# A change to a kernel

A Trainium2 kernel in raw Bass. Each change is traced through the code before it is run; then its result is given, and at the end why.

## The inputs

From the reference program:

~~~python
kernel_name = 'mk_audio_tower_d1_tok_audfeat512_r4_428c8b'
~~~

The reference program's inputs, by name, type and shape:

~~~text
x: float32 [16, 512, 128]
L0_tok_W0: float32 [128, 1024]
L0_tok_b0: float32 [128]
L0_tok_pos0: float32 [1, 127, 128]
L0_tok_W1: float32 [128, 2048]
L0_tok_b1: float32 [128]
L0_tok_pos1: float32 [1, 63, 128]
L0_tok_W2: float32 [128, 4096]
L0_tok_b2: float32 [128]
L0_tok_pos2: float32 [1, 31, 128]
L0_tok_scale_emb: float32 [3, 128]
L0_attn_w_qkv: float32 [384, 128]
L0_attn_w_agg: float32 [128, 128]
L0_attn_b_agg: float32 [128]
L0_ffn_expert_weights: float32 [1024, 2]
L0_ffn_expert_indices: int32 [1024, 2]
L0_ffn_w1: float32 [8, 128, 512]
L0_ffn_w2: float32 [8, 512, 128]
~~~

## The kernel

This version passes the check below. Parts that the changes do not touch are left out, as marked.

~~~python
from contextlib import ExitStack
import concourse.bass as bass
from concourse import mybir
F32 = mybir.dt.float32
F32R = mybir.dt.float32r
I32 = mybir.dt.int32
U32 = mybir.dt.uint32
ALU = mybir.AluOpType
ACT = mybir.ActivationFunctionType
AX_X = mybir.AxisListType.X
P = 128
BATCH, CTX = 16, 512
PATCHES = (8, 16, 32)
N_SCALE = tuple((CTX - p) // (p // 2) + 1 for p in PATCHES)
N_AT = (0, N_SCALE[0], N_SCALE[0] + N_SCALE[1])
N = sum(N_SCALE)
N0, N1 = P, N - P
NE = N + 1
TAPS = sum(PATCHES)
TAP_AT = (0, PATCHES[0], PATCHES[0] + PATCHES[1])
R4 = 4
GROUP = 4
HEADS, DH = 8, 16
HALF = HEADS // 2
EPS = 1e-5
T_FFN, TOP_K, EXPERTS, FFN = 1024, 2, 8, 512
TJ = T_FFN // P
COLS = TJ * TOP_K
FC = FFN // P
N_TILES = T_FFN * TOP_K // P + EXPERTS - 1
TILE_N = (N0, N1)
G_PREP, G_LAST = BATCH // GROUP - 2, BATCH // GROUP - 1
PART = 3
ROUND = 2 * PART
ROUNDS = -(-N_TILES // ROUND)
EXPERT_SLOT = G_PREP * GROUP + 2
def tiles_of(n, lo, hi):
    if n is None or not 0 <= n < ROUNDS:
        return range(0)
    return range(n * ROUND + lo, min(n * ROUND + hi, N_TILES))
def part_tiles(n, h):
    return tiles_of(n, h * PART, (h + 1) * PART)
FFN_BATCHES = -(-T_FFN // N)
H1M_AFTER = FFN_BATCHES + FFN_BATCHES % 2
WT_PARTS = ((0, 8), (8, 24), (24, 40), (40, 56))
C_IDENT, C_TRI, C_ONES, C_IOTA, C_THR, C_LT, C_TILE = 0, P, 2 * P, 3 * P, 4 * P, 5 * P, 5 * P + 64
C_KONE = C_TILE + N_TILES * EXPERTS
C_SEL = C_KONE + 1
C_END = C_SEL + 16 * P
MAX_ROW = 48
def build(nc, x, wt, pos, bias, wqkv, wagg, bagg, consts, ew, ei, w1, w2, out):
    with ExitStack() as ctx:
        def sb(name, shape, dt=F32):
            return ctx.enter_context(nc.sbuf_tensor(name, shape, dt))
        def sem(name):
            return ctx.enter_context(nc.semaphore(name))
        x_sb = sb("x_sb", [P, BATCH, R4, CTX // R4])
        wt_sb = sb("wt_sb", [P, TAPS, P])
        bias_sb = sb("bias_sb", [P, 6])
        comb = sb("comb", [P, N])
        wqkv_sb = sb("wqkv_sb", [P, 3 * P])
        wagg_sb = sb("wagg_sb", [P, P])
        bagg_sb = sb("bagg_sb", [P, P])
        c_sb = sb("c_sb", [P, C_SEL])
        sel_r = sb("sel_r", [P, 4, 4, P], F32R)
# ... lines 66 to 80 left out
        v_aug = sb("v_aug", [P, 2, 2, HEADS, 32])
        q_st = sb("q_st", [P, HALF, NE], F32R)
        k_st = sb("k_st", [P, HALF, NE], F32R)
        nmax = sb("nmax", [P, 2, HALF, P], F32R)
        probs = sb("probs", [P, 2, 2, 2, 2, NE])
        o_raw = sb("o_raw", [P, 2, N])
        rden = sb("rden", [P, 2, HEADS])
        o_sb = sb("o_sb", [P, 2, P])
        o_T = sb("o_T", [P, N])
        h1 = sb("h1", [P, 2, 2, P])
        w1_sb = sb("w1_sb", [P, EXPERTS, FFN])
        w2_sb = sb("w2_sb", [P, EXPERTS, FC, P])
        ew_sb = sb("ew_sb", [P, TJ, TOP_K])
        ei_sb = sb("ei_sb", [P, TJ, TOP_K], I32)
        ei_f = sb("ei_f", [P, COLS])
        onehot = sb("onehot", [P, COLS, EXPERTS])
        before = sb("before", [P, COLS + 1, EXPERTS])
        rank = sb("rank", [P, COLS, EXPERTS])
        cmp_t = sb("cmp_t", [P, EXPERTS, 16])
        tiles_e = sb("tiles_e", [P, EXPERTS])
        lt_t = sb("lt_t", [P, EXPERTS, EXPERTS])
        base_e = sb("base_e", [P, EXPERTS])
        end_e = sb("end_e", [P, EXPERTS])
        base_s = sb("base_s", [P, EXPERTS])
        slot_f = sb("slot_f", [P, COLS])
        slot_u = sb("slot_u", [P, COLS], U32)
        te_t = sb("te_t", [P, N_TILES, EXPERTS])
        te_f = sb("te_f", [P, N_TILES])
        te_i = sb("te_i", [P, N_TILES], I32)
# ... lines 110 to 116 left out
        zs = sb("zs", [P, ROUND, P])
        zsT = sb("zsT", [P, ROUND, P])
# ... lines 119 to 122 left out
        sel_sb = g_sb[:].rearrange("p c d -> p (c d)")[:, 0:C_END - C_SEL]
        tok_ps = ctx.enter_context(nc.psum_tensor("tok_ps", [P, 2, 512], F32))
        s_ps = ctx.enter_context(nc.psum_tensor("s_ps", [P, 4, 512], F32))
        m_ps = ctx.enter_context(nc.psum_tensor("m_ps", [P, 2, 512], F32))
        z_dram = nc.dram_tensor("z_slots", (N_TILES * P, P), F32, kind="Internal").ap()
        y_dram = nc.dram_tensor("y_slots", (N_TILES * P, P), F32, kind="Internal").ap()
        ident = c_sb[:, C_IDENT:C_IDENT + P]
        out_rows = out.rearrange("b n d -> (b n) d")
        consts_in, sel_in, small_in = sem("consts_in"), sem("sel_in"), sem("small_in")
        idx_in, ew_in = sem("idx_in"), sem("ew_in")
        x_in = [sem(f"x_in{g}") for g in range(BATCH // GROUP)]
        wt_in = [sem(f"wt_in{s}") for s in range(len(WT_PARTS))]
        w1_in, w2_in = sem("w1_in"), sem("w2_in")
        zero_set, z_cleared = sem("zero_set"), sem("z_cleared")
        pads_set, psum_set = sem("pads_set"), sem("psum_set")
        consts_r = sem("consts_r")
        comb_step, comb_ready = sem("comb_step"), sem("comb_ready")
        tok_done, hT_ready = sem("tok_done"), sem("hT_ready")
# ... lines 141 to 155 left out
        route = sem("route")
        onehot_ready, counted = sem("onehot_ready"), sem("counted")
        routed = sem("routed")
# ... lines 159 to 161 left out
        zs_in = [sem(f"zs_in{h}") for h in range(2)]
        zs_turned, zsT_ready = sem("zs_turned"), sem("zsT_ready")
        w1_ready, hid_done, hidT_ready = sem("w1_ready"), sem("hid_done"), sem("hidT_ready")
        y_done, y_ready = sem("y_done"), sem("y_ready")
        y_out = [sem(f"y_out{h}") for h in range(2)]
        gathered = [sem(f"gathered{i}") for i in range(COLS // 4)]
        combined = sem("combined")
        final_out = sem("final_out")
        block = ctx.enter_context(nc.Block())
        @block.sync
        def _(sp):
            def load_x(g):
                gs = slice(GROUP * g, GROUP * (g + 1))
                sp.dma_start(x_sb[:, gs], x[:, gs]).then_inc(x_in[g], 16)
            def load_wt(n):
                lo, hi = WT_PARTS[n]
                sp.dma_start(wt_sb[:, lo:hi], wt[:, lo:hi]).then_inc(wt_in[n], 16)
            load_wt(0)
            load_x(0)
            load_wt(1)
            load_wt(2)
            load_wt(3)
            load_x(1)
            load_x(2)
            load_x(3)
            sp.dma_start(w1_sb[:], w1.rearrange("e h f -> h e f")).then_inc(w1_in, 16)
            sp.dma_start(w2_sb[:], w2.rearrange("e (c p) d -> p e c d", p=P)).then_inc(w2_in, 16)
            sp.wait_ge(zero_set, 1)
            sp.dma_start(z_dram.rearrange("(i p) d -> p i d", p=P),
                         zero[:].unsqueeze(1).to_broadcast([P, N_TILES, P])).then_inc(z_cleared, 16)
            def store_h1(b, par):
                to = out[b] if isinstance(b, int) else out[bass.ds(b, 1)].squeeze(0)
                sp.wait_ge(h1_ready, b + 1)
                sp.dma_start(to[0:N0, :], h1[:, par, 0, :]).then_inc(stored, 16)
                sp.dma_start(to[N0:N, :], h1[0:N1, par, 1, :]).then_inc(stored, 16)
                sp.wait_ge(stored, b * 32 + 32)
                sp.sem_inc(h1_free, 1)
            with sp.Fori(0, H1M_AFTER // 2) as i:
                for par in range(2):
                    store_h1(i * 2 + par, par)
            sp.wait_ge(stored, 32 * FFN_BATCHES)
            sp.dma_start(h1m[:], out_rows[0:T_FFN].rearrange("(j p) d -> p j d", p=P)).then_inc(h1m_in, 16)
            def rows(dram, tiles):
                return dram[tiles[0] * P:(tiles[-1] + 1) * P, :].rearrange("(i p) d -> p i d", p=P)
            def load_zs(n):
                for h in range(2):
                    tiles = part_tiles(n, h)
                    if n:
                        sp.wait_ge(zs_turned, 2 * n - 1 + h)
                    sp.dma_start(zs[:, h * PART:h * PART + len(tiles), :],
                                 rows(z_dram, tiles)).then_inc(zs_in[h], 16)
            def store_y(n):
                for h in range(2):
                    tiles = part_tiles(n, h)
                    sp.wait_ge(y_ready, 2 * n + h + 1)
                    sp.dma_start(rows(y_dram, tiles), y_sb[:, h * PART:h * PART + len(tiles), :]).then_inc(y_out[h], 16)
            for b in range(H1M_AFTER, EXPERT_SLOT):
                if b == EXPERT_SLOT - 1:
# ... lines 220 to 229 left out
            for b in range(EXPERT_SLOT + ROUNDS + 1, BATCH):
                store_h1(b, b % 2)
            sp.wait_ge(combined, COLS)
            sp.dma_start(out_rows[0:T_FFN].rearrange("(j p) d -> p j d", p=P), h1m[:]).then_inc(final_out, 16)
            sp.wait_ge(final_out, 16)
        @block.gpsimd
        def _(pool):
# ... lines 237 to 244 left out
            g.memset(v_aug[:], 0.0).then_inc(pads_set, 1)
            pool.wait_ge(pads_set, 1)
            g.memset(v_aug[:, :, :, :, DH:DH + 1], 1.0).then_inc(pads_set, 1)
            def stage1(b, par):
                pool.wait_ge(mv_ready, b * 2 + 2)
                g.tensor_tensor(var_eps[:], mv[:, :, 1], eps_t[:, 0:2], ALU.add).then_inc(eps_added, 1)
                pool.wait_ge(eps_added, b + 1)
                g.tensor_tensor(rstd[:], var_eps[:], mhalf_t[:, 0:2], ALU.pow).then_inc(rstd_ready, 1)
                pool.wait_ge(h_ready, b + 1)
                g.tensor_tensor(hb[:, par], h_sb[:], bagg_sb[:].unsqueeze(1).to_broadcast([P, 2, P]),
                                ALU.add).then_inc(hb_ready, 1)
            pool.wait_ge(small_in, 16 * 5)
            with pool.Fori(0, G_PREP * GROUP // 2) as i:
                for par in range(2):
                    stage1(i * 2 + par, par)
            def scatter(c):
                pool.wait_ge(z2_ready, c // TOP_K + 1)
                g.indirect_dma_start(
                    z_dram, bass.IndirectOffsetOnAxis(ap=slot_u[:, c:c + 1], axis=0),
                    z2[:, c // TOP_K, :], None).then_inc(scattered, 16)
            def gather(c):
                g.indirect_dma_start(
                    g_sb[:, c, :], None, y_dram,
                    bass.IndirectOffsetOnAxis(ap=slot_u[:, c:c + 1], axis=0)).then_inc(gathered[c // 4], 16)
            def fetch_w1(n, h):
                for i in part_tiles(n, h):
                    e = pool.value_load(te_i[0:1, i:i + 1], min_val=0, max_val=EXPERTS - 1)
                    if n:
                        pool.wait_ge(hid_done, i - ROUND + 1)
                    g.tensor_copy(w1_now[:, i % ROUND, :],
                                  w1_sb[:, bass.ds(e, 1), :].rearrange("p a f -> p (a f)")).then_inc(w1_ready, 1)
            first = G_PREP * GROUP
            stage1(first, 0)
            stage1(first + 1, 1)
            pool.wait_ge(mv2_ready, TJ)
            g.tensor_tensor(var_eps2[:], mv2[:, :, 1], eps_t[:], ALU.add).then_inc(eps2_added, 1)
            pool.wait_ge(eps2_added, 1)
            g.tensor_tensor(rstd2[:], var_eps2[:], mhalf_t[:], ALU.pow).then_inc(rstd2_ready, 1)
            pool.wait_ge(routed, 1)
            pool.wait_ge(z_cleared, 16)
            for c in range(COLS // 2):
                scatter(c)
# ... lines 287 to 304 left out
        def _(act):
            s = nc.scalar
            def stage1_head(b, first=False):
                if not first:
                    act.wait_ge(hb_ready, b)
                act.wait_ge(h_turned, b + 1)
                s.copy(h_sb[:], m_ps[:, 0, 0:2 * P].rearrange("p (t d) -> p t d", t=2)).then_inc(h_ready, 1)
            def stage1_zT(b):
                act.wait_ge(z_turned, b + 1)
                s.copy(zT[:], m_ps[:, 1, 0:N]).then_inc(zT_ready, 1)
            def stage1_hi(b):
                act.wait_ge(qk_done, b + 1)
                s.copy(qk_hi[:, :, 0:N], m_ps[:, 0, 0:2 * N].rearrange("p (w n) -> p w n", w=2)).then_inc(hi_ready, 1)
            def stage1_v(b, par):
                act.wait_ge(v_done, b + 1)
                s.copy(v_aug[:, par, :, :, 0:DH],
                       m_ps[:, 1, 0:2 * P].rearrange("p (t h d) -> p t h d", t=2, h=HEADS)).then_inc(v_ready, 1)
            def stage1_k(b):
                for f in range(2):
                    act.wait_ge(stacked, b * 2 + (f + 1))
                    s.activation(k_st[:, 2 * f:2 * f + 2, :].rearrange("p j n -> p (j n)"),
                                 s_ps[:, 2 * f + 1, 0:2 * NE], ACT.Identity,
                                 bias=c_sb[:, C_KONE:C_KONE + 1]).then_inc(k_st_ready, 1)
            def exps(b, t, f):
                n = TILE_N[t]
                act.wait_ge(s2_done, b * 4 + (2 * t + f + 1))
                s.activation(probs[0:n, t, f].rearrange("p r j n -> p r (j n)"),
                             s_ps[0:n, 2 * f:2 * f + 2, 0:2 * NE], ACT.Exp,
                             scale=DH ** -0.5).then_inc(probs_ready, 1)
            def stage2_oraw(b):
                act.wait_ge(pv_done, b + 1)
                s.copy(o_raw[:], m_ps[:, 0, 0:2 * N].rearrange("p (r n) -> p r n", r=2)).then_inc(o_raw_ready, 1)
            def stage2_oT(b):
                act.wait_ge(on_turned, b + 1)
                s.copy(o_T[:], m_ps[:, 0, 0:N]).then_inc(oT_ready, 1)
            def slot(b, par, n=None):
                stage1_head(b + 1)
                exps(b, 0, 0)
# ... lines 343 to 354 left out
            def gelus(n, lo, hi):
                for i in tiles_of(n, lo, hi):
                    act.wait_ge(hid_done, i + 1)
                    s.activation(hidT[:, i % ROUND].rearrange("p c s -> p (c s)"), tok_ps[:, i % 2, :],
                                 ACT.Gelu).then_inc(hidT_ready, 1)
            act.dma_start(ei_sb[:], ei.rearrange("(j p) k -> p j k", p=P)).then_inc(idx_in, 16)
            act.dma_start(c_sb[:, 0:C_SEL], consts[:, 0:C_SEL]).then_inc(consts_in, 16)
            for dst, src in ((comb, pos), (bias_sb, bias), (wqkv_sb, wqkv), (wagg_sb, wagg), (bagg_sb, bagg)):
                act.dma_start(dst[:], src).then_inc(small_in, 16)
            act.dma_start(sel_sb, consts[:, C_SEL:C_END]).then_inc(sel_in, 16)
            act.dma_start(ew_sb[:], ew.rearrange("(j p) k -> p j k", p=P)).then_inc(ew_in, 16)
            act.wait_ge(pads_set, 2)
            act.wait_ge(consts_in, 16)
            stage1_head(0, True)
            stage1_zT(0)
            stage1_hi(0)
            stage1_k(0)
            stage1_v(0, 0)
            with act.Fori(0, G_PREP) as g:
# ... lines 374 to 382 left out
        @block.vector
        def _(dve):
            v = nc.vector
            v.memset(m_ps[:], 0.0).then_inc(psum_set, 1)
            dve.wait_ge(consts_in, 16)
            v.tensor_copy(ident_r[:], ident).then_inc(consts_r, 1)
            steps = [0]
            def link(ins):
                steps[0] += 1
                ins.then_inc(route, 1)
                dve.wait_ge(route, steps[0])
            dve.wait_ge(idx_in, 16)
            link(v.tensor_copy(ei_f[:], ei_sb[:].rearrange("p j k -> p (j k)")))
            v.tensor_tensor(onehot[:], ei_f[:].unsqueeze(2).to_broadcast([P, COLS, EXPERTS]),
                            c_sb[:, C_IOTA:C_IOTA + P].rearrange("p (c e) -> p c e", e=EXPERTS),
                            ALU.is_equal).then_inc(onehot_ready, 1)
            link(v.memset(before[:, 0, :], 0.0))
            dve.wait_ge(counted, 2)
            for c in range(COLS):
                link(v.tensor_tensor(before[:, c + 1, :], before[:, c, :],
# ... lines 403 to 417 left out
            link(v.tensor_copy(slot_u[:], slot_f[:]))
            link(v.tensor_tensor(te_t[:], end_e[:].unsqueeze(1).to_broadcast([P, N_TILES, EXPERTS]),
                                 c_sb[:, C_TILE:C_TILE + N_TILES * EXPERTS].rearrange("p (i e) -> p i e", e=EXPERTS),
                                 ALU.is_le))
            link(v.tensor_reduce(te_f[:], te_t[:], AX_X, ALU.add))
            v.tensor_scalar(te_i[:], te_f[:], float(EXPERTS - 1), None, ALU.min).then_inc(routed, 1)
            dve.wait_ge(sel_in, 16)
            v.tensor_copy(sel_r[:].rearrange("p a j m -> p (a j m)"),
                          sel_sb).then_inc(consts_r, 1)
            dve.wait_ge(small_in, 16 * 5)
            for i in range(3):
                v.tensor_scalar(comb[:, N_AT[i]:N_AT[i] + N_SCALE[i]], comb[:, N_AT[i]:N_AT[i] + N_SCALE[i]],
                                bias_sb[:, i:i + 1], bias_sb[:, 3 + i:4 + i], ALU.add, ALU.add).then_inc(comb_ready, 1)
            dve.wait_ge(comb_ready, 3)
            def hT_evac(g):
                dve.wait_ge(tok_done, g * 3 + 3)
                for i, src in enumerate((tok_ps[:, 0, 0:GROUP * N_SCALE[0]],
                                         tok_ps[:, 1, 0:GROUP * N_SCALE[1]],
                                         tok_ps[:, 1, GROUP * N_SCALE[1]:GROUP * (N_SCALE[1] + N_SCALE[2])])):
                    a, n = N_AT[i], N_SCALE[i]
                    v.tensor_tensor(hT[:, :, a:a + n], src.rearrange("p (b n) -> p b n", b=GROUP),
                                    comb[:, a:a + n].unsqueeze(1).to_broadcast([P, GROUP, n]),
                                    ALU.add).then_inc(hT_ready, 1)
            def stage1_stats(b):
                dve.wait_ge(h_ready, b + 1)
                for t in range(2):
                    v.bn_stats(stats[:, t, :], h_sb[:, t, :]).then_inc(stats_ready, 1)
                dve.wait_ge(stats_ready, b * 2 + 2)
                v.tensor_copy(counts[:], stats[:, :, 0])
                for t in range(2):
                    v.bn_aggr(mv[:, t, :], stats[:, t, :]).then_inc(mv_ready, 1)
            def stage1_z(b):
                dve.wait_ge(rstd_ready, b + 1)
                for t in range(2):
                    v.tensor_scalar(z_sb[:, t, :], h_sb[:, t, :], mv[:, t, 0:1], rstd[:, t:t + 1],
                                    ALU.subtract, ALU.mult).then_inc(z_ready, 1)
            def stage1_lo(b):
                dve.wait_ge(hi_ready, b + 1)
                v.tensor_tensor(qk_lo[:, :, 0:N], m_ps[:, 0, 0:2 * N].rearrange("p (w n) -> p w n", w=2),
                                qk_hi[:, :, 0:N].bitcast(F32), ALU.subtract).then_inc(lo_ready, 1)
            def stage1_max(b, t):
                n = TILE_N[t]
                for f in range(2):
                    dve.wait_ge(s1_done, b * 4 + (2 * t + f + 1))
                    dst = nmax[0:n, t, 2 * f:2 * f + 2, :].rearrange("p j (r m) -> p r j m", r=2)[:, :, :, MAX_ROW]
                    src = s_ps[0:n, 2 * f:2 * f + 2, 0:2 * NE].rearrange("p r (j n) -> p r j n", j=2)[:, :, :, 0:N]
                    v.tensor_reduce(dst, src, AX_X, ALU.max, negate=True).then_inc(max_ready, 1)
            def stage1_q(b):
                for f in range(2):
                    dve.wait_ge(stacked, b * 2 + (f + 1))
                    v.tensor_copy(q_st[:, 2 * f:2 * f + 2, :].rearrange("p j n -> p (j n)"),
                                  s_ps[:, 2 * f, 0:2 * NE]).then_inc(q_st_ready, 1)
            def stage2_shift(b):
                for f in range(2):
                    dve.wait_ge(max_placed, b * 2 + (f + 1))
                    qv = q_st[:, 2 * f:2 * f + 2, :].rearrange("p j n -> p (j n)")
                    v.tensor_tensor(qv, s_ps[:, 2 * f, 0:2 * NE], qv.bitcast(F32), ALU.add).then_inc(q_shifted, 1)
            def stage2_norm(b):
                dve.wait_ge(o_turned, b + 1)
                for t in range(2):
                    n = TILE_N[t]
                    o = m_ps[0:n, 1, 256 * t:256 * (t + 1)].rearrange("p (h e) -> p h e", e=32)
                    v.reciprocal(rden[0:n, t, :], o[:, :, DH]).then_inc(rden_ready, 1)
                dve.wait_ge(rden_ready, b * 2 + 2)
                for t in range(2):
                    n = TILE_N[t]
                    o = m_ps[0:n, 1, 256 * t:256 * (t + 1)].rearrange("p (h e) -> p h e", e=32)
                    v.tensor_tensor(o_sb[0:n, t, :].rearrange("p (h d) -> p h d", d=DH), o[:, :, 0:DH],
                                    rden[0:n, t, :].unsqueeze(2).to_broadcast([n, HEADS, DH]),
                                    ALU.mult).then_inc(o_ready, 1)
            def stage2_h1(b, par):
                dve.wait_ge(agg_done, b + 1)
                dve.wait_ge(hb_ready, b + 1)
                dve.wait_ge(h1_free, b + 1)
                v.tensor_tensor(h1[:, par], m_ps[:, 1, 0:2 * P].rearrange("p (t d) -> p t d", t=2),
                                hb[:, par], ALU.add).then_inc(h1_ready, 1)
            def slot(b, par, j, g=None, n=-2, prepare=False):
                stage1_stats(b + 1)
# ... lines 496 to 503 left out
                    prepare_z()
                if 0 < n <= ROUNDS:
                    y_evac(n - 1, 1)
                if n == 0:
                    hT_evac(g + 1)
                if 0 <= n < ROUNDS:
                    zsT_evac(n)
                stage1_q(b + 1)
                stage1_max(b + 1, 0)
                stage2_norm(b)
                stage1_max(b + 1, 1)
                if j == GROUP - 2 and g is not None and n != 0:
                    hT_evac(g + 1)
                stage2_h1(b, par)
            def prepare_stats():
                dve.wait_ge(h1m_in, 16)
                for i in range(TJ):
                    v.bn_stats(stats2[:, i, :], h1m[:, i, :]).then_inc(stats2_ready, 1)
                for i in range(TJ):
                    dve.wait_ge(stats2_ready, i + 1)
                    v.bn_aggr(mv2[:, i, :], stats2[:, i, :]).then_inc(mv2_ready, 1)
            def prepare_z():
                dve.wait_ge(rstd2_ready, 1)
                for i in range(TJ):
                    v.tensor_scalar(z2[:, i, :], h1m[:, i, :], mv2[:, i, 0:1], rstd2[:, i:i + 1],
                                    ALU.subtract, ALU.mult).then_inc(z2_ready, 1)
            def combine(cols):
                for c in cols:
                    i, k = c // TOP_K, c % TOP_K
                    dve.wait_ge(gathered[c // 4], 64)
                    dve.wait_ge(ew_in, 16)
                    if k:
                        dve.wait_ge(combined, c)
                    v.scalar_tensor_tensor(out=h1m[:, i, :], in0=g_sb[:, c, :], scalar=ew_sb[:, i, k:k + 1],
                                           in1=h1m[:, i, :], op0=ALU.mult, op1=ALU.add).then_inc(combined, 1)
            def zsT_evac(n):
                for h in range(2):
                    tiles = part_tiles(n, h)
                    dve.wait_ge(zs_turned, 2 * n + h + 1)
                    v.tensor_copy(zsT[:, h * PART:h * PART + len(tiles), :].rearrange("p i s -> p (i s)"),
                                  tok_ps[:, h, 0:len(tiles) * P]).then_inc(zsT_ready, 1)
            def y_evac(n, h):
                tiles = part_tiles(n, h)
                dve.wait_ge(y_done, 2 * n + h + 1)
                if n:
                    dve.wait_ge(y_out[h], n * 16)
                v.tensor_copy(y_sb[:, h * PART:h * PART + len(tiles), :].rearrange("p i d -> p (i d)"),
                              tok_ps[:, h, 0:len(tiles) * P]).then_inc(y_ready, 1)
            hT_evac(0)
            stage1_stats(0)
            stage1_z(0)
            stage1_lo(0)
            stage1_q(0)
            stage1_max(0, 0)
            stage1_max(0, 1)
            with dve.Fori(0, G_PREP) as g:
                for j in range(GROUP):
# ... lines 561 to 568 left out
            stage2_h1(BATCH - 1, 1)
        @block.tensor
        def _(pe):
            def tok(g, lo, hi):
                for c in range(lo, hi):
                    i = 0 if c < TAP_AT[1] else 1 if c < TAP_AT[2] else 2
                    t = c - TAP_AT[i]
                    st = PATCHES[i] // 2 // R4
                    q0, n = t // R4, N_SCALE[i]
                    xs = x_sb[:, bass.ds(g * GROUP, GROUP), t % R4, q0:q0 + (n - 1) * st + 1:st]
                    o0 = 0 if i < 2 else GROUP * N_SCALE[1]
                    dst = tok_ps[:, min(i, 1), o0:o0 + GROUP * n].rearrange("p (b n) -> p b n", b=GROUP)
                    mm = pe.matmul(dst, wt_sb[:, c, :], xs, start=(t == 0), stop=(t == PATCHES[i] - 1))
                    if t == PATCHES[i] - 1:
                        mm.then_inc(tok_done, 1)
            def h_turn(j):
                pe.transpose(m_ps[:, 0, 0:P], hT[:, j, 0:N0], ident)
                pe.transpose(m_ps[0:N1, 0, P:2 * P], hT[:, j, N0:N], ident).then_inc(h_turned, 1)
            def z_turn(b):
                pe.wait_ge(z_ready, b * 2 + 2)
                pe.transpose(m_ps[:, 1, 0:N0], z_sb[:, 0, :], ident)
                pe.transpose(m_ps[:, 1, N0:N], z_sb[0:N1, 1, :], ident[0:N1, 0:N1]).then_inc(z_turned, 1)
            def project(b):
                pe.wait_ge(zT_ready, b + 1)
                for w in range(2):
                    mm = pe.matmul(m_ps[:, 0, w * N:(w + 1) * N], wqkv_sb[:, w * P:(w + 1) * P], zT[:],
                                   start=True, stop=True)
                mm.then_inc(qk_done, 1)
                pe.matmul(m_ps[:, 1, 0:P], zT[:, 0:N0], wqkv_sb[:, 2 * P:3 * P], start=True, stop=True)
                pe.matmul(m_ps[0:N1, 1, P:2 * P], zT[:, N0:N], wqkv_sb[:, 2 * P:3 * P],
                          start=True, stop=True).then_inc(v_done, 1)
            def stack(b, first=False):
                pe.wait_ge(lo_ready, b + 1)
                for f in range(2):
                    if not first:
                        pe.wait_ge(probs_ready, b * 4 + (f - 1))
                    for w in range(2):
                        for jj in range(2):
                            j = 2 * f + jj
                            dst = s_ps[:, 2 * f + w, jj * NE:(jj + 1) * NE]
                            pe.matmul(dst, sel_r[:, 2 * w, j, :], qk_hi[:, w, :], start=True, stop=False)
                            mm = pe.matmul(dst, sel_r[:, 2 * w + 1, j, :], qk_lo[:, w, :], start=False, stop=True)
                    mm.then_inc(stacked, 1)
            def scores(a, bb, t, f, done):
                n = TILE_N[t]
# ... lines 614 to 620 left out
            def s1(b, t, f):
                if t == 0:
                    pe.wait_ge(q_st_ready, b * 2 + (f + 1))
                    pe.wait_ge(k_st_ready, b * 2 + (f + 1))
                else:
                    pe.wait_ge(max_ready, b * 4 + (f + 1))
                scores(q_st, k_st, t, f, s1_done)
            def place_max(b, f):
                pe.wait_ge(max_ready, b * 4 + (3 + f))
                for jj in range(2):
                    for t in range(2):
                        n = TILE_N[t]
                        w = P if t == 0 else NE - P
                        o = jj * NE + P * t
                        mm = pe.matmul(s_ps[:, 2 * f, o:o + w], nmax[0:n, t, 2 * f + jj, :], ident_r[0:n, 0:w],
                                       start=True, stop=True)
                mm.then_inc(max_placed, 1)
            def s2(b, t, f):
                if t == 0:
                    pe.wait_ge(q_shifted, b * 2 + (f + 1))
                else:
                    pe.wait_ge(probs_ready, b * 4 + (f + 1))
                scores(k_st, q_st, t, f, s2_done)
            def pv(b, par, r, last=False):
                if r == 0:
                    pe.wait_ge(probs_ready, b * 4 + 4)
                    if not last:
                        pe.wait_ge(lo_ready, b + 2)
                for t in range(2):
                    n = TILE_N[t]
                    for j in range(HALF):
                        mm = pe.matmul(m_ps[32 * j:32 * j + 32, 0, r * N:(r + 1) * N],
                                       v_aug[0:n, par, t, HALF * r + j, :],
                                       probs[0:n, t, j // 2, r, j % 2, 0:N],
                                       start=(t == 0), stop=(t == 1))
                if r == 1:
                    mm.then_inc(pv_done, 1)
            def o_turn(b):
                pe.wait_ge(o_raw_ready, b + 1)
                for t in range(2):
                    n = TILE_N[t]
                    for r in range(2):
                        mm = pe.transpose(m_ps[0:n, 1, 256 * t + P * r:256 * t + P * (r + 1)],
                                          o_raw[:, r, P * t:P * t + n], ident)
                mm.then_inc(o_turned, 1)
            def on_turn(b):
                pe.wait_ge(o_ready, b * 2 + 2)
                pe.transpose(m_ps[:, 0, 0:N0], o_sb[:, 0, :], ident)
                pe.transpose(m_ps[:, 0, N0:N], o_sb[0:N1, 1, :], ident[0:N1, 0:N1]).then_inc(on_turned, 1)
            def aggregate(b):
                pe.wait_ge(oT_ready, b + 1)
                pe.matmul(m_ps[:, 1, 0:P], o_T[:, 0:N0], wagg_sb[:], start=True, stop=True)
                pe.matmul(m_ps[0:N1, 1, P:2 * P], o_T[:, N0:N], wagg_sb[:], start=True,
                          stop=True).then_inc(agg_done, 1)
            def weight(c):
                return 4 if c < TAP_AT[1] else 2 if c < TAP_AT[2] else 1
            SHARE = (0, 5, 12, 28, TAPS)
            FILL = (4, 2, 2, 2, 2, 4, 2, 2, 2, 1)
            FILL_FIRST = (5, 2, 2, 2, 2, 4, 0, 0, 0, 0)
            pe.wait_ge(x_in[0], 16)
            for n, (lo, hi) in enumerate(WT_PARTS):
                pe.wait_ge(wt_in[n], 16)
                tok(0, lo, hi)
                if n == 0:
                    pe.wait_ge(consts_in, 16)
                    pe.wait_ge(onehot_ready, 1)
                    oh = onehot[:].rearrange("p c e -> p (c e)")
                    for bank, c in enumerate((C_TRI, C_ONES)):
                        pe.matmul(s_ps[:, bank, 0:P], c_sb[:, c:c + P], oh, start=True,
                                  stop=True).then_inc(counted, 1)
            pe.wait_ge(psum_set, 1)
            pe.wait_ge(hT_ready, 3)
            h_turn(0)
            pe.wait_ge(x_in[1], 16)
            tok(1, SHARE[0], SHARE[1])
            z_turn(0)
            pe.wait_ge(small_in, 16 * 5)
            project(0)
            pe.wait_ge(consts_r, 2)
            pe.wait_ge(routed, 1)
            stack(0, first=True)
            for t in range(2):
                for f in range(2):
                    s1(0, t, f)
            for q in x_in[1:]:
                pe.wait_ge(q, 16)
            def zs_turn(n):
                for h in range(2):
                    if n:
                        pe.wait_ge(y_ready, 2 * n - 1 + h)
                    pe.wait_ge(zs_in[h], 16 * (n + 1))
                    for k, i in enumerate(part_tiles(n, h)):
                        mm = pe.transpose(tok_ps[:, h, k * P:(k + 1) * P], zs[:, i % ROUND, :], ident)
                    mm.then_inc(zs_turned, 1)
            def hidden(n, lo, hi):
                for i in tiles_of(n, lo, hi):
                    if i % ROUND < 2:
                        pe.wait_ge(zsT_ready, 2 * n + 2)
                    else:
                        pe.wait_ge(hidT_ready, i - 1)
                    pe.wait_ge(w1_ready, i + 1)
                    for c in range(FC):
                        mm = pe.matmul(tok_ps[:, i % 2, c * P:(c + 1) * P], w1_now[:, i % ROUND, c * P:(c + 1) * P],
                                       zsT[:, i % ROUND, :], start=True, stop=True)
                    mm.then_inc(hid_done, 1)
            def down(n, lo, hi):
                for i in tiles_of(n, lo, hi):
                    h, k = (i % ROUND) // PART, i % PART
                    e = pe.value_load(te_i[0:1, i:i + 1], min_val=0, max_val=EXPERTS - 1)
                    if k == 0:
                        pe.wait_ge(hidT_ready, min(n * ROUND + ROUND, N_TILES))
                    for c in range(FC):
                        mm = pe.matmul(tok_ps[:, h, k * P:(k + 1) * P], hidT[:, i % ROUND, c, :],
                                       w2_sb[:, bass.ds(e, 1), c, :].rearrange("p a d -> p (a d)"),
                                       start=(c == 0), stop=(c == FC - 1))
                    if i == part_tiles(n, h)[-1]:
                        mm.then_inc(y_done, 1)
            def slot(group, j, g=None, n=-2):
                b, par = group * GROUP + j, j % 2
                share = (j + 1) % GROUP
                lo, hi = (SHARE[share], SHARE[share + 1]) if g is not None else (0, 0)
                whole = sum(weight(c) for c in range(lo, hi))
                at = [lo, 0]
                if share == 0:
                    pe.wait_ge(hT_ready, group * 3 + 6)
                fills = FILL_FIRST if n == 0 else FILL
                def fill(k):
                    start = at[0]
                    while at[0] < hi and at[1] < sum(fills[:k + 1]) * whole / sum(fills):
                        at[1] += weight(at[0])
                        at[0] += 1
                    if at[0] > start:
                        tok(g, start, at[0])
                h_turn((j + 1) % GROUP)
                fill(0)
                down(n - 1, 0, 1)
                place_max(b, 0)
                place_max(b, 1)
                fill(1)
                down(n - 1, 1, 2)
                s2(b, 0, 0)
                s2(b, 0, 1)
                fill(2)
                down(n - 1, 2, 3)
# ... lines 765 to 771 left out
                s2(b, 1, 1)
                fill(5)
                down(n - 1, 5, 6)
                if n == 0:
                    pe.wait_ge(hT_ready, 3 * (G_LAST + 1))
                    pe.wait_ge(w2_in, 16)
                if 0 <= n < ROUNDS:
                    zs_turn(n)
                stack(b + 1)
                pv(b, par, 0)
                s1(b + 1, 0, 0)
                hidden(n, 0, 1)
                pv(b, par, 1)
                s1(b + 1, 0, 1)
                fill(6)
                hidden(n, 1, 2)
# ... lines 788 to 815 left out
def constants(np):
# ... lines 817 to 830 left out
    c[:, C_IOTA:C_IOTA + P] = np.tile(np.arange(EXPERTS), COLS)
    c[:, C_THR:C_THR + P] = np.tile(np.arange(16) * P, EXPERTS)
# ... lines 833 to 836 left out
def kernel(**inputs):
    import numpy as np
    import concourse.bacc as bacc
    from concourse.bass_utils import run_bass_kernel_spmd
    a = {k: np.asarray(v) for k, v in inputs.items()}
    arrays = {
        "x": a["x"].transpose(2, 0, 1).reshape(P, BATCH, CTX // R4, R4).transpose(0, 1, 3, 2),
        "wt": np.concatenate([a[f"L0_tok_W{i}"].reshape(P, p, P).transpose(2, 1, 0)
                              for i, p in enumerate(PATCHES)], axis=1),
        "pos": np.concatenate([a[f"L0_tok_pos{i}"][0] for i in range(3)], axis=0).T,
        "bias": np.stack([a[f"L0_tok_b{i}"] for i in range(3)]
                         + [a["L0_tok_scale_emb"][i] for i in range(3)], axis=1),
        "wqkv": a["L0_attn_w_qkv"].T,
        "wagg": a["L0_attn_w_agg"].T,
# ... lines 851 to 859 left out
    aps = [nc.dram_tensor(k, v.shape, mybir.dt.from_np(v.dtype), kind="ExternalInput").ap() for k, v in arrays.items()]
    out = nc.dram_tensor("out", (BATCH, N, P), F32, kind="ExternalOutput").ap()
# ... lines 862 to 865 left out
~~~

## The check

Each version is built for the chip and then run in the instruction-level simulator with its race detector on. The run must end, and the outputs must be finite and agree with the reference within bounds. A version can fail by a data race, a semaphore race, a deadlock, NaN or inf, wrong values, a read of memory that it has not written, or a refusal by the build. The simulator fills memory that was never written with NaN and refuses most reads of bytes that still belong to an earlier tile.

## Change 1, to the kernel above

~~~diff
--- before.py
+++ after.py
@@ -42,7 +42,8 @@
     return tiles_of(n, h * PART, (h + 1) * PART)
 FFN_BATCHES = -(-T_FFN // N)
 H1M_AFTER = FFN_BATCHES + FFN_BATCHES % 2
-WT_PARTS = ((0, 8), (8, 24), (24, 40), (40, 56))
+WT_PARTS = ((0, 2), (2, 8), (8, 16), (16, 24), (24, 32), (32, 40), (40, 56))
+TAP_ORDER = tuple(tuple(sorted(range(p), key=lambda t: (t % R4, t))) for p in PATCHES)
 C_IDENT, C_TRI, C_ONES, C_IOTA, C_THR, C_LT, C_TILE = 0, P, 2 * P, 3 * P, 4 * P, 5 * P, 5 * P + 64
 C_KONE = C_TILE + N_TILES * EXPERTS
 C_SEL = C_KONE + 1
@@ -84,6 +85,7 @@
         nmax = sb("nmax", [P, 2, HALF, P], F32R)
         probs = sb("probs", [P, 2, 2, 2, 2, NE])
         o_raw = sb("o_raw", [P, 2, N])
+        warm = sb("warm", [P, 1])
         rden = sb("rden", [P, 2, HEADS])
         o_sb = sb("o_sb", [P, 2, P])
         o_T = sb("o_T", [P, N])
@@ -129,8 +131,10 @@
         ident = c_sb[:, C_IDENT:C_IDENT + P]
         out_rows = out.rearrange("b n d -> (b n) d")
         consts_in, sel_in, small_in = sem("consts_in"), sem("sel_in"), sem("small_in")
+        wqkv_in, agg_in = sem("wqkv_in"), sem("agg_in")
         idx_in, ew_in = sem("idx_in"), sem("ew_in")
-        x_in = [sem(f"x_in{g}") for g in range(BATCH // GROUP)]
+        x_in0 = [sem(f"x_in0_{m}") for m in range(R4)]
+        x_in = [sem(f"x_in{g}") for g in range(1, BATCH // GROUP)]
         wt_in = [sem(f"wt_in{s}") for s in range(len(WT_PARTS))]
         w1_in, w2_in = sem("w1_in"), sem("w2_in")
         zero_set, z_cleared = sem("zero_set"), sem("z_cleared")
@@ -170,20 +174,18 @@
         block = ctx.enter_context(nc.Block())
         @block.sync
         def _(sp):
-            def load_x(g):
-                gs = slice(GROUP * g, GROUP * (g + 1))
-                sp.dma_start(x_sb[:, gs], x[:, gs]).then_inc(x_in[g], 16)
             def load_wt(n):
                 lo, hi = WT_PARTS[n]
                 sp.dma_start(wt_sb[:, lo:hi], wt[:, lo:hi]).then_inc(wt_in[n], 16)
-            load_wt(0)
-            load_x(0)
-            load_wt(1)
-            load_wt(2)
-            load_wt(3)
-            load_x(1)
-            load_x(2)
-            load_x(3)
+            for m in range(R4):
+                if m < 2:
+                    load_wt(m)
+                sp.dma_start(x_sb[:, 0:GROUP, m], x[:, 0:GROUP, m]).then_inc(x_in0[m], 16)
+            for n in range(2, len(WT_PARTS)):
+                load_wt(n)
+            for g in range(1, BATCH // GROUP):
+                gs = slice(GROUP * g, GROUP * (g + 1))
+                sp.dma_start(x_sb[:, gs], x[:, gs]).then_inc(x_in[g - 1], 16)
             sp.dma_start(w1_sb[:], w1.rearrange("e h f -> h e f")).then_inc(w1_in, 16)
             sp.dma_start(w2_sb[:], w2.rearrange("e (c p) d -> p e c d", p=P)).then_inc(w2_in, 16)
             sp.wait_ge(zero_set, 1)
@@ -253,7 +255,7 @@
                 pool.wait_ge(h_ready, b + 1)
                 g.tensor_tensor(hb[:, par], h_sb[:], bagg_sb[:].unsqueeze(1).to_broadcast([P, 2, P]),
                                 ALU.add).then_inc(hb_ready, 1)
-            pool.wait_ge(small_in, 16 * 5)
+            pool.wait_ge(agg_in, 32)
             with pool.Fori(0, G_PREP * GROUP // 2) as i:
                 for par in range(2):
                     stage1(i * 2 + par, par)
@@ -358,13 +360,17 @@
                     s.activation(hidT[:, i % ROUND].rearrange("p c s -> p (c s)"), tok_ps[:, i % 2, :],
                                  ACT.Gelu).then_inc(hidT_ready, 1)
             act.dma_start(ei_sb[:], ei.rearrange("(j p) k -> p j k", p=P)).then_inc(idx_in, 16)
-            act.dma_start(c_sb[:, 0:C_SEL], consts[:, 0:C_SEL]).then_inc(consts_in, 16)
-            for dst, src in ((comb, pos), (bias_sb, bias), (wqkv_sb, wqkv), (wagg_sb, wagg), (bagg_sb, bagg)):
-                act.dma_start(dst[:], src).then_inc(small_in, 16)
+            act.dma_start(comb[:], pos).then_inc(small_in, 16)
+            act.dma_start(bias_sb[:], bias).then_inc(small_in, 16)
+            act.dma_start(c_sb[:], consts[:, 0:C_SEL]).then_inc(consts_in, 16)
+            act.dma_start(wqkv_sb[:], wqkv).then_inc(wqkv_in, 16)
+            act.dma_start(bagg_sb[:], bagg).then_inc(agg_in, 16)
+            act.dma_start(wagg_sb[:], wagg).then_inc(agg_in, 16)
             act.dma_start(sel_sb, consts[:, C_SEL:C_END]).then_inc(sel_in, 16)
             act.dma_start(ew_sb[:], ew.rearrange("(j p) k -> p j k", p=P)).then_inc(ew_in, 16)
+            act.wait_ge(consts_in, 16)
+            s.activation(warm[:], c_sb[:, C_KONE:C_KONE + 1], ACT.Exp)
             act.wait_ge(pads_set, 2)
-            act.wait_ge(consts_in, 16)
             stage1_head(0, True)
             stage1_zT(0)
             stage1_hi(0)
@@ -386,6 +392,51 @@
             v.memset(m_ps[:], 0.0).then_inc(psum_set, 1)
             dve.wait_ge(consts_in, 16)
             v.tensor_copy(ident_r[:], ident).then_inc(consts_r, 1)
+            dve.wait_ge(small_in, 32)
+            for i in range(3):
+                v.tensor_scalar(comb[:, N_AT[i]:N_AT[i] + N_SCALE[i]], comb[:, N_AT[i]:N_AT[i] + N_SCALE[i]],
+                                bias_sb[:, i:i + 1], bias_sb[:, 3 + i:4 + i], ALU.add, ALU.add).then_inc(comb_ready, 1)
+            dve.wait_ge(comb_ready, 3)
+            steps = [0]
+            def link(ins):
+                steps[0] += 1
+                ins.then_inc(route, 1)
+                dve.wait_ge(route, steps[0])
+            dve.wait_ge(idx_in, 16)
+            link(v.tensor_copy(ei_f[:], ei_sb[:].rearrange("p j k -> p (j k)")))
+            v.tensor_tensor(onehot[:], ei_f[:].unsqueeze(2).to_broadcast([P, COLS, EXPERTS]),
+                            c_sb[:, C_IOTA:C_IOTA + P].rearrange("p (c e) -> p c e", e=EXPERTS),
+                            ALU.is_equal).then_inc(onehot_ready, 1)
+            link(v.memset(before[:, 0, :], 0.0))
+            dve.wait_ge(counted, 2)
+            for c in range(COLS):
+                link(v.tensor_tensor(before[:, c + 1, :], before[:, c, :],
+                                     s_ps[:, 1, c * EXPERTS:(c + 1) * EXPERTS], ALU.add))
+            total = before[:, COLS, :]
+            link(v.tensor_tensor(cmp_t[:], total.unsqueeze(2).to_broadcast([P, EXPERTS, 16]),
+                                 c_sb[:, C_THR:C_THR + P].rearrange("p (e m) -> p e m", m=16), ALU.is_gt))
+            link(v.tensor_reduce(tiles_e[:], cmp_t[:], AX_X, ALU.add))
+            link(v.tensor_tensor(lt_t[:], tiles_e[:].unsqueeze(1).to_broadcast([P, EXPERTS, EXPERTS]),
+                                 c_sb[:, C_LT:C_LT + 64].rearrange("p (e f) -> p e f", f=EXPERTS), ALU.mult))
+            link(v.tensor_reduce(base_e[:], lt_t[:], AX_X, ALU.add))
+            link(v.tensor_tensor(end_e[:], base_e[:], tiles_e[:], ALU.add))
+            link(v.tensor_scalar(base_s[:], base_e[:], float(P), None, ALU.mult))
+            link(v.tensor_tensor(rank[:], before[:, 0:COLS, :],
+                                 s_ps[:, 0, 0:P].rearrange("p (c e) -> p c e", e=EXPERTS), ALU.add))
+            link(v.tensor_tensor(rank[:], rank[:], base_s[:].unsqueeze(1).to_broadcast([P, COLS, EXPERTS]), ALU.add))
+            link(v.tensor_tensor(rank[:], rank[:], onehot[:], ALU.mult))
+            link(v.tensor_reduce(slot_f[:], rank[:], AX_X, ALU.add))
+            link(v.tensor_copy(slot_u[:], slot_f[:]))
+            link(v.tensor_tensor(te_t[:], end_e[:].unsqueeze(1).to_broadcast([P, N_TILES, EXPERTS]),
+                                 c_sb[:, C_TILE:C_TILE + N_TILES * EXPERTS].rearrange("p (i e) -> p i e", e=EXPERTS),
+                                 ALU.is_le))
+            link(v.tensor_reduce(te_f[:], te_t[:], AX_X, ALU.add))
+            v.tensor_scalar(te_i[:], te_f[:], float(EXPERTS - 1), None, ALU.min).then_inc(routed, 1)
+            dve.wait_ge(small_in, 32)
+            for i in range(3):
+                v.tensor_scalar(comb[:, N_AT[i]:N_AT[i] + N_SCALE[i]], comb[:, N_AT[i]:N_AT[i] + N_SCALE[i]],
+                                bias_sb[:, i:i + 1], bias_sb[:, 3 + i:4 + i], ALU.add, ALU.add).then_inc(comb_ready, 1)
+            dve.wait_ge(comb_ready, 3)
             steps = [0]
             def link(ins):
                 steps[0] += 1
@@ -424,17 +475,13 @@
             dve.wait_ge(sel_in, 16)
             v.tensor_copy(sel_r[:].rearrange("p a j m -> p (a j m)"),
                           sel_sb).then_inc(consts_r, 1)
-            dve.wait_ge(small_in, 16 * 5)
-            for i in range(3):
-                v.tensor_scalar(comb[:, N_AT[i]:N_AT[i] + N_SCALE[i]], comb[:, N_AT[i]:N_AT[i] + N_SCALE[i]],
-                                bias_sb[:, i:i + 1], bias_sb[:, 3 + i:4 + i], ALU.add, ALU.add).then_inc(comb_ready, 1)
-            dve.wait_ge(comb_ready, 3)
             def hT_evac(g):
-                dve.wait_ge(tok_done, g * 3 + 3)
                 for i, src in enumerate((tok_ps[:, 0, 0:GROUP * N_SCALE[0]],
                                          tok_ps[:, 1, 0:GROUP * N_SCALE[1]],
                                          tok_ps[:, 1, GROUP * N_SCALE[1]:GROUP * (N_SCALE[1] + N_SCALE[2])])):
                     a, n = N_AT[i], N_SCALE[i]
+                    if i < 2:
+                        dve.wait_ge(tok_done, g * 3 + (1 if i == 0 else 3))
                     v.tensor_tensor(hT[:, :, a:a + n], src.rearrange("p (b n) -> p b n", b=GROUP),
                                     comb[:, a:a + n].unsqueeze(1).to_broadcast([P, GROUP, n]),
                                     ALU.add).then_inc(hT_ready, 1)
@@ -507,8 +554,10 @@
                 if n == 0:
                     hT_evac(g + 1)
                 if 0 <= n < ROUNDS:
-                    zsT_evac(n)
+                    zsT_evac(n, 0)
                 stage1_q(b + 1)
+                if 0 <= n < ROUNDS:
+                    zsT_evac(n, 1)
                 stage1_max(b + 1, 0)
                 stage2_norm(b)
                 stage1_max(b + 1, 1)
@@ -536,12 +585,11 @@
                         dve.wait_ge(combined, c)
                     v.scalar_tensor_tensor(out=h1m[:, i, :], in0=g_sb[:, c, :], scalar=ew_sb[:, i, k:k + 1],
                                            in1=h1m[:, i, :], op0=ALU.mult, op1=ALU.add).then_inc(combined, 1)
-            def zsT_evac(n):
-                for h in range(2):
-                    tiles = part_tiles(n, h)
-                    dve.wait_ge(zs_turned, 2 * n + h + 1)
-                    v.tensor_copy(zsT[:, h * PART:h * PART + len(tiles), :].rearrange("p i s -> p (i s)"),
-                                  tok_ps[:, h, 0:len(tiles) * P]).then_inc(zsT_ready, 1)
+            def zsT_evac(n, h):
+                tiles = part_tiles(n, h)
+                dve.wait_ge(zs_turned, 2 * n + h + 1)
+                v.tensor_copy(zsT[:, h * PART:h * PART + len(tiles), :].rearrange("p i s -> p (i s)"),
+                              tok_ps[:, h, 0:len(tiles) * P]).then_inc(zsT_ready, 1)
             def y_evac(n, h):
                 tiles = part_tiles(n, h)
                 dve.wait_ge(y_done, 2 * n + h + 1)
@@ -572,14 +620,14 @@
             def tok(g, lo, hi):
                 for c in range(lo, hi):
                     i = 0 if c < TAP_AT[1] else 1 if c < TAP_AT[2] else 2
-                    t = c - TAP_AT[i]
+                    t = TAP_ORDER[i][c - TAP_AT[i]]
                     st = PATCHES[i] // 2 // R4
                     q0, n = t // R4, N_SCALE[i]
                     xs = x_sb[:, bass.ds(g * GROUP, GROUP), t % R4, q0:q0 + (n - 1) * st + 1:st]
                     o0 = 0 if i < 2 else GROUP * N_SCALE[1]
                     dst = tok_ps[:, min(i, 1), o0:o0 + GROUP * n].rearrange("p (b n) -> p b n", b=GROUP)
-                    mm = pe.matmul(dst, wt_sb[:, c, :], xs, start=(t == 0), stop=(t == PATCHES[i] - 1))
-                    if t == PATCHES[i] - 1:
+                    mm = pe.matmul(dst, wt_sb[:, c, :], xs, start=(c == TAP_AT[i]), stop=(c == TAP_AT[i] + PATCHES[i] - 1))
+                    if c == TAP_AT[i] + PATCHES[i] - 1:
                         mm.then_inc(tok_done, 1)
             def h_turn(j):
                 pe.transpose(m_ps[:, 0, 0:P], hT[:, j, 0:N0], ident)
@@ -677,11 +725,17 @@
             SHARE = (0, 5, 12, 28, TAPS)
             FILL = (4, 2, 2, 2, 2, 4, 2, 2, 2, 1)
             FILL_FIRST = (5, 2, 2, 2, 2, 4, 0, 0, 0, 0)
-            pe.wait_ge(x_in[0], 16)
+            for m in range(R4):
+                if m < 2:
+                    pe.wait_ge(wt_in[m], 16)
+                pe.wait_ge(x_in0[m], 16)
+                tok(0, 2 * m, 2 * m + 2)
             for n, (lo, hi) in enumerate(WT_PARTS):
+                if n < 2:
+                    continue
                 pe.wait_ge(wt_in[n], 16)
                 tok(0, lo, hi)
-                if n == 0:
+                if n == 4:
                     pe.wait_ge(consts_in, 16)
                     pe.wait_ge(onehot_ready, 1)
                     oh = onehot[:].rearrange("p c e -> p (c e)")
@@ -691,11 +745,14 @@
             pe.wait_ge(psum_set, 1)
             pe.wait_ge(hT_ready, 3)
             h_turn(0)
-            pe.wait_ge(x_in[1], 16)
-            tok(1, SHARE[0], SHARE[1])
+            pe.wait_ge(x_in[0], 16)
+            tok(1, 0, SHARE[1] - 2)
             z_turn(0)
-            pe.wait_ge(small_in, 16 * 5)
+            tok(1, SHARE[1] - 2, SHARE[1] - 1)
+            pe.wait_ge(wqkv_in, 16)
             project(0)
+            tok(1, SHARE[1] - 1, SHARE[1])
+            pe.wait_ge(agg_in, 32)
             pe.wait_ge(consts_r, 2)
             pe.wait_ge(routed, 1)
             stack(0, first=True)
@@ -704,14 +761,15 @@
                     s1(0, t, f)
             for q in x_in[1:]:
                 pe.wait_ge(q, 16)
-            def zs_turn(n):
-                for h in range(2):
-                    if n:
-                        pe.wait_ge(y_ready, 2 * n - 1 + h)
-                    pe.wait_ge(zs_in[h], 16 * (n + 1))
-                    for k, i in enumerate(part_tiles(n, h)):
-                        mm = pe.transpose(tok_ps[:, h, k * P:(k + 1) * P], zs[:, i % ROUND, :], ident)
-                    mm.then_inc(zs_turned, 1)
+            def zs_turn(n, h):
+                if not 0 <= n < ROUNDS:
+                    return
+                if n:
+                    pe.wait_ge(y_ready, 2 * n - 1 + h)
+                pe.wait_ge(zs_in[h], 16 * (n + 1))
+                for k, i in enumerate(part_tiles(n, h)):
+                    mm = pe.transpose(tok_ps[:, h, k * P:(k + 1) * P], zs[:, i % ROUND, :], ident)
+                mm.then_inc(zs_turned, 1)
             def hidden(n, lo, hi):
                 for i in tiles_of(n, lo, hi):
                     if i % ROUND < 2:
@@ -741,8 +799,6 @@
                 lo, hi = (SHARE[share], SHARE[share + 1]) if g is not None else (0, 0)
                 whole = sum(weight(c) for c in range(lo, hi))
                 at = [lo, 0]
-                if share == 0:
-                    pe.wait_ge(hT_ready, group * 3 + 6)
                 fills = FILL_FIRST if n == 0 else FILL
                 def fill(k):
                     start = at[0]
@@ -751,11 +807,16 @@
                         at[0] += 1
                     if at[0] > start:
                         tok(g, start, at[0])
-                h_turn((j + 1) % GROUP)
+                if share == 0:
+                    place_max(b, 0)
+                    place_max(b, 1)
+                    pe.wait_ge(hT_ready, group * 3 + 6)
+                h_turn(share)
                 fill(0)
+                if share:
+                    place_max(b, 0)
+                    place_max(b, 1)
                 down(n - 1, 0, 1)
-                place_max(b, 0)
-                place_max(b, 1)
                 fill(1)
                 down(n - 1, 1, 2)
                 s2(b, 0, 0)
@@ -775,9 +836,9 @@
                 if n == 0:
                     pe.wait_ge(hT_ready, 3 * (G_LAST + 1))
                     pe.wait_ge(w2_in, 16)
-                if 0 <= n < ROUNDS:
-                    zs_turn(n)
+                zs_turn(n, 0)
                 stack(b + 1)
+                zs_turn(n, 1)
                 pv(b, par, 0)
                 s1(b + 1, 0, 0)
                 hidden(n, 0, 1)
@@ -841,7 +902,7 @@
     a = {k: np.asarray(v) for k, v in inputs.items()}
     arrays = {
         "x": a["x"].transpose(2, 0, 1).reshape(P, BATCH, CTX // R4, R4).transpose(0, 1, 3, 2),
-        "wt": np.concatenate([a[f"L0_tok_W{i}"].reshape(P, p, P).transpose(2, 1, 0)
+        "wt": np.concatenate([a[f"L0_tok_W{i}"].reshape(P, p, P).transpose(2, 1, 0)[:, list(TAP_ORDER[i])]
                               for i, p in enumerate(PATCHES)], axis=1),
         "pos": np.concatenate([a[f"L0_tok_pos{i}"][0] for i in range(3)], axis=0).T,
         "bias": np.stack([a[f"L0_tok_b{i}"] for i in range(3)]
~~~

### Trace

1. Hunks in diff order:
   - `WT_PARTS` goes from 4 to 7 parts; new `TAP_ORDER`.
   - New SBUF `warm` [P,1].
   - New semaphores `wqkv_in`, `agg_in`, `x_in0[4]`; `x_in` shrinks to 3 entries.
   - SP: group 0 of x is loaded in four phase slices, weights in seven parts.
   - Pool: `stage1` is gated by `agg_in` 32.
   - ACT: DMA order changes, `small_in` now totals 32, and a warm Exp is added before the `pads_set` wait.
   - DVE: 45 lines are added after the `ident_r` copy: comb adds, the whole routing chain, `routed`, then comb adds again.
   - DVE: the late comb adds after `sel_r` are removed; `hT_evac` waits are split.
   - DVE: `zsT_evac` takes `h`, with `stage1_q` between the halves.
   - PE: taps are permuted, start/stop go by `c`, and the opening is reordered.
   - PE: `zs_turn(n, h)`; `place_max` and `h_turn` are reordered around the `hT_ready` wait.
   - Host: `wt` is permuted by `TAP_ORDER`.

2. Do the taps still match their loads? For p=8 the sort by `(t % 4, t)` gives 0,4,1,5,2,6,3,7. `tok(0, 2 * m, 2 * m + 2)` uses c=0,1 with phase 0, c=2,3 with phase 1, and so on to c=6,7 with phase 3. Slice m is waited for by `pe.wait_ge(x_in0[m], 16)`. Weight part 0 covers c 0..1 and part 1 covers c 2..7, waited for at m=0 and m=1. Part 2 onward covers 8..55 without a gap. The host permutes W with the same tuple. The start flag falls on c=0, 8 and 24, the first issued tap of each patch. Patches 1 and 2 share bank 1, and patch 2 starts only at c=24, after patch 1 has stopped at c=23, so a cleared bit harms no open sum. This part holds.

3. Are the input waits complete? `x_in[0]` is now group 1 and is waited for before `tok(1, ...)`. `for q in x_in[1:]` covers groups 2 and 3. `small_in` gets 16 from comb and 16 from bias, and DVE waits for 32. `wqkv_in` is waited for before `project(0)`; `agg_in` gets two increments and is waited for at 32 by Pool before it reads `bagg_sb`, and by PE. Each multi-DMA wait asks for the full sum, so partial completions cannot pass it.

4. Is the warm Exp legal? `s.activation(warm[:], c_sb[:, C_KONE:C_KONE + 1], ACT.Exp)` reads SBUF fp32 after `act.wait_ge(consts_in, 16)`. The column lies within `c_sb`, whose width is C_SEL = C_KONE + 1. Nothing printed reads `warm`. It adds four bytes per partition.

5. Did the added DVE block replace the old chain? The hunk `@@ -386,6 +392,51 @@` adds 45 lines and ends in context `steps = [0]` / `def link(ins):`. The next hunk is `-424,17 +475,13`; the offset is 51 on both sides of the gap, so old lines 392 to 423 remain. The old chain was not removed. DVE now runs: comb adds, wait 3, chain A, `routed`, comb adds again, wait 3, chain B (kept), `routed`, `sel_r`.

6. What do the semaphores hold during the second comb adds? The first pass takes `comb_ready` 0 to 3 and waits for 3, so the first results have landed. The second pass computes `comb = comb + bias + scale` in place again and takes the count to 6, but its `dve.wait_ge(comb_ready, 3)` is met already. Two consequences follow: comb holds bias and scale embedding twice, and the later read of `comb[:, a:a + n]` in `hT_evac` has no wait for counts 4..6.

7. What does chain A leave in `route`? Its links: ei_f, before[0], 16 counts (COLS = 8*2), then cmp_t, tiles_e, lt_t, base_e, end_e, base_s, three for rank, slot_f, slot_u, te_t, te_f. That is 1+1+16+13 = 31. Each wait in chain A asks for exactly the current count, so chain A is ordered.

8. Chain B starts with `steps = [0]` again. The first link issues `v.tensor_copy(ei_f[:], ...)`, raises `route` to 32 and waits for `route >= 1`. The value is already 31, so the wait passes at once. The next instruction is `v.tensor_tensor(onehot[:], ei_f[:]...)`, which reads ei_f. Nothing waits for the 32nd increment. A middle trip: c=7 of the counts issues `before[:, 8, :]`, taking the value to 31+10 = 41, and waits for 10; c=8 then reads `before[:, 8, :]` unordered. The last link takes it to 62 and waits for 31, met by chain A alone. So every wait in chain B orders nothing that chain B wrote.

9. Does DVE queue order save it? The queue is in-order issue, but the Trainium skill's VectorE page says the drain between instructions does not make a same-engine read-after-write safe, with stale tails measured, and a semaphore is what orders it. The kernel itself waits at each such pair, for example `dve.wait_ge(stats_ready, b * 2 + 2)` before `bn_aggr`. The copy to ei_f and its read stand next to each other, on every schedule. This is an unordered write/read pair.

10. Is something stopped earlier by a cycle? PE reaches `wait_ge(onehot_ready, 1)` after weight part 4; DVE needs only `consts_in`, `small_in` and `idx_in` to give it, all from ACT DMAs issued before any ACT wait. `counted` 2 then comes from PE, releasing chain A. `hT_ready` 3 is reached after chain B, whose waits are all met. No cycle is seen.

11. Does PE overwrite `s_ps` while chain B reads it? `stack(0)` waits for `lo_ready` 1, which DVE issues after chain B, and for `consts_r` 2, also after. `routed` 1 is met by chain A alone, but `scatter` waits for `z2_ready`, which comes much later from DVE. These cross-engine accesses are ordered.

12. Does the split `hT_evac` meet a bank conflict? The i=0 read of tok_ps bank 0 waits for `tok_done` g*3+1, while PE may still write bank 1; the reads of bank 1 wait for g*3+3. The next group's bank 0 write is behind `pe.wait_ge(hT_ready, group * 3 + 6)`, which sits after `place_max` and before `fill(0)`. For hT reuse, the evacuation at j=2 follows `stage1_stats(b+1)`, hence `h_ready`, hence the last `h_turn(3)`. It is ordered.

13. The split of `zs_turn`: half 0 precedes `stack`, half 1 follows; DVE takes `zsT_evac(n, 0)`, `stage1_q`, `zsT_evac(n, 1)`, which matches. `hidden` still waits for `2 * n + 2`. The lines of `slot` left out are not guessed at.

14. Weighing: two faults come from the duplicated block. The doubled bias in comb would shift the tokens and give wrong values, but that shows only at the output comparison. The unordered read of ei_f in chain B comes early, is certain on every schedule, and a race detector sees it while the kernel runs. The forecast is a data race on DVE's own SBUF operands, first at ei_f in the second routing chain, with wrong values as the fallback if same-engine pairs were not counted.

Verdict before the run: it fails with a data race (chance of passing: 2 in 100).

### Result

The version failed with a data race.

~~~text
RaceCondition: Single-core race (core 0)
READ(ei_f) without proper synchronization with prior op WRITE(ei_f) which is DVE instruction #42, but this READ is only synchronized with DVE instructions through #37.
Prior Instruction I-1327 : DVE TensorCopy wait:S[idx_in]>=16 out=[dt.float32@ei_f_set:[[16, 128], [1, 16]]] in=[dt.int32@ei_sb_set:[[16, 128], [1, 16]]]  update:S[route]++1
Current Instruction I-1329 : DVE TensorTensor wait:S[route]>=1 out=[dt.float32@onehot_set:[[128, 128], [1, 128]]] in=[dt.float32@ei_f_set:[[16, 128], [1, 16], [0, 8]], dt.float32@c_sb_set+384:[[889, 128], [1, 128]]] op=AluOpType.is_equal  update:S[onehot_ready]++1
~~~

## Trying a fix

Step 8 found this fault: I-1329 reads `ei_f` after `wait:S[route]>=1`, already met by the first chain, so I-1327 (DVE #42) is unordered. Steps 5 and 6 name the source: a duplicated block. One chain and one set of `comb` adds must go.

~~~diff
--- before.py
+++ after.py
@@ -393,44 +393,4 @@
             dve.wait_ge(consts_in, 16)
             v.tensor_copy(ident_r[:], ident).then_inc(consts_r, 1)
-            dve.wait_ge(small_in, 32)
-            for i in range(3):
-                v.tensor_scalar(comb[:, N_AT[i]:N_AT[i] + N_SCALE[i]], comb[:, N_AT[i]:N_AT[i] + N_SCALE[i]],
-                                bias_sb[:, i:i + 1], bias_sb[:, 3 + i:4 + i], ALU.add, ALU.add).then_inc(comb_ready, 1)
-            dve.wait_ge(comb_ready, 3)
-            steps = [0]
-            def link(ins):
-                steps[0] += 1
-                ins.then_inc(route, 1)
-                dve.wait_ge(route, steps[0])
-            dve.wait_ge(idx_in, 16)
-            link(v.tensor_copy(ei_f[:], ei_sb[:].rearrange("p j k -> p (j k)")))
-            v.tensor_tensor(onehot[:], ei_f[:].unsqueeze(2).to_broadcast([P, COLS, EXPERTS]),
-                            c_sb[:, C_IOTA:C_IOTA + P].rearrange("p (c e) -> p c e", e=EXPERTS),
-                            ALU.is_equal).then_inc(onehot_ready, 1)
-            link(v.memset(before[:, 0, :], 0.0))
-            dve.wait_ge(counted, 2)
-            for c in range(COLS):
-                link(v.tensor_tensor(before[:, c + 1, :], before[:, c, :],
-                                     s_ps[:, 1, c * EXPERTS:(c + 1) * EXPERTS], ALU.add))
-            total = before[:, COLS, :]
-            link(v.tensor_tensor(cmp_t[:], total.unsqueeze(2).to_broadcast([P, EXPERTS, 16]),
-                                 c_sb[:, C_THR:C_THR + P].rearrange("p (e m) -> p e m", m=16), ALU.is_gt))
-            link(v.tensor_reduce(tiles_e[:], cmp_t[:], AX_X, ALU.add))
-            link(v.tensor_tensor(lt_t[:], tiles_e[:].unsqueeze(1).to_broadcast([P, EXPERTS, EXPERTS]),
-                                 c_sb[:, C_LT:C_LT + 64].rearrange("p (e f) -> p e f", f=EXPERTS), ALU.mult))
-            link(v.tensor_reduce(base_e[:], lt_t[:], AX_X, ALU.add))
-            link(v.tensor_tensor(end_e[:], base_e[:], tiles_e[:], ALU.add))
-            link(v.tensor_scalar(base_s[:], base_e[:], float(P), None, ALU.mult))
-            link(v.tensor_tensor(rank[:], before[:, 0:COLS, :],
-                                 s_ps[:, 0, 0:P].rearrange("p (c e) -> p c e", e=EXPERTS), ALU.add))
-            link(v.tensor_tensor(rank[:], rank[:], base_s[:].unsqueeze(1).to_broadcast([P, COLS, EXPERTS]), ALU.add))
-            link(v.tensor_tensor(rank[:], rank[:], onehot[:], ALU.mult))
-            link(v.tensor_reduce(slot_f[:], rank[:], AX_X, ALU.add))
-            link(v.tensor_copy(slot_u[:], slot_f[:]))
-            link(v.tensor_tensor(te_t[:], end_e[:].unsqueeze(1).to_broadcast([P, N_TILES, EXPERTS]),
-                                 c_sb[:, C_TILE:C_TILE + N_TILES * EXPERTS].rearrange("p (i e) -> p i e", e=EXPERTS),
-                                 ALU.is_le))
-            link(v.tensor_reduce(te_f[:], te_t[:], AX_X, ALU.add))
-            v.tensor_scalar(te_i[:], te_f[:], float(EXPERTS - 1), None, ALU.min).then_inc(routed, 1)
             dve.wait_ge(small_in, 32)
             for i in range(3):
~~~

One routing chain remains, so `route` starts at 0 and each wait asks for the increment of its own link. `comb` receives bias and scale embedding once, and `comb_ready` 3 covers all three adds. The kept chain is the one from the passing kernel. The remaining risk is a second fault in the reordered PE slots or the split `zsT_evac`, whose surroundings are partly left out; their printed waits match, so a pass is likely. Chance of passing: 91 in 100.

The patched version passed the check.

The run confirms that one routing chain and one set of `comb` adds pass the check; the patched version was not run on a chip. The patch cures the fault and gives up nothing of the change: the adds stay ahead of the chain. Deleting the later copy instead would serve too, provided the `sel_in` wait and `sel_r` copy stay. The chain kept here has left-out lines, which the patch leaves untouched.

## Why change 1 failed

The message and the VectorE page of the Trainium skill point to one rule: queue order alone does not order a same-engine read after a write. The check asks for a wait that cannot be met before the write has completed, or an explicit drain between the two. In the passing kernel the chain ran once, from `route` 0, so each wait named its own increment.

That page measures stale reads between adjacent DVE instructions. At `ei_f` a stale read would return the first chain's equal values; at the in-place `rank` steps, which are printed in the first chain and left out in the second, the old contents would differ, and a stale read could give wrong slots on a chip (not run). Finite wrong values from the doubled `comb` addition would be likely too (not run).

The trace in hindsight. The trace's forecast was right, and step 8 decided it. Step 7's sum of 31 and step 5's offset of 51 recount correctly. The result settles that same-engine DVE pairs are checked. Of step 6's second fault, bias and scale embedding added twice and `comb` read without a wait for counts 4 to 6, the failing run did not reach that read or the output comparison; the patched version does not have the fault, since one set of adds is deleted. Step 13 left the unprinted lines of `slot` open, and the pass in the simulator gives no sign of a fault there.

To carry over. When a block is moved earlier, check that the old copy is gone. If a Python step counter restarts while its semaphore does not, every wait built from it that asks for no more than the value already reached is met at once and orders nothing that is written after the restart.
